# A change to a kernel

A Trainium2 kernel in Tile for eight cores. Each change is traced through the code before it is run; then its result is given, and at the end why.

## The inputs

From the reference program:

~~~python
kernel_name = 'mk_adj_ffn_d1_adj_r2_e0c368'
~~~

The reference program's inputs, by name, type and shape, before any split over the cores:

~~~text
x: bfloat16 [128, 64, 128]
adj: bfloat16 [64, 64]
L0_gnn_W1: bfloat16 [256, 128]
L0_gnn_b1: bfloat16 [256]
L0_gnn_g1: bfloat16 [256]
L0_gnn_be1: bfloat16 [256]
L0_gnn_W2: bfloat16 [128, 256]
L0_gnn_b2: bfloat16 [128]
L0_gnn_g2: bfloat16 [128]
L0_gnn_be2: bfloat16 [128]
L0_ffn_router_w: bfloat16 [8, 128]
L0_ffn_w1: bfloat16 [8, 341, 128]
L0_ffn_w2: bfloat16 [8, 128, 341]
L0_ffn_w3: bfloat16 [8, 341, 128]
~~~

## The kernel

This version passes the check below.

~~~python
import concourse.bass as bass
import concourse.tile as tile
from concourse import mybir
from concourse.libnrt import PhysicalAddress, fabric_of
from concourse.replica_groups import get_dma_mask_from_physical, logical_to_physical_core_id
BF = mybir.dt.bfloat16
F32 = mybir.dt.float32
AF = mybir.ActivationFunctionType
ALU = mybir.AluOpType
AX = mybir.AxisListType
ET = mybir.EngineType
EPS = 1e-5
TOK = 1024
NT = 8
E, H, C = 8, 341, 128
T, Q = 11, 31
NG = 2
KP = 124
NCH = NG * T
LAG = 7
def input_shard_spec():
    return {"x": (("core_a", "core_b", "hbm"), None, None)}
def kernel(tc, ins, outs):
    nc = tc.nc
    with (
        tc.sbuf_pool(name="const", bufs=1) as cp,
        tc.sbuf_pool(name="act", bufs=4) as wp,
        tc.psum_pool(name="ps", bufs=1) as pp,
        tc.manual_schedule(engines={ET.PE, ET.Activation, ET.DVE, ET.Pool, ET.SP}),
    ):
        body(tc, nc, ins, outs[0], cp, wp, pp)
def body(tc, nc, ins, out, cp, wp, pp):
    V, S, G, PE = nc.vector, nc.scalar, nc.gpsimd, nc.tensor
    group = [list(range(8))]
    def sb(shape, dt, name, pool=cp, **kw):
        return pool.tile(shape, dt, name=name, **kw)
    def psum(name, tag, dt):
        return pp.tile([128, 512 if dt is F32 else 1024], dt, name=name, tag=tag, bufs={"g": 6, "w": 1, "d": 1}[tag])
    def psg(name, dt=F32):
        return psum(name, "g", dt)
    def psw(name, dt=F32):
        return psum(name, "w", dt)
    def psd(name, dt=F32):
        return psum(name, "d", dt)
    x_tok = sb([128, NT, C], BF, "x_tok")
    a2 = sb([128, 64], BF, "a2")
    xr = ins["x"].rearrange("b n c -> (b n) c").rearrange("(t p) c -> p t c", p=128)
    w1n = sb([128, 2, 128], BF, "w1n")
    w2n = sb([128, 256], BF, "w2n")
    rwn = sb([8, 128], BF, "rwn")
    bn = sb([128, 6], BF, "bn")
    nat = {nm: sb([KP, NG, T * C], BF, nm + "nat") for nm in ("w1", "w3")}
    nat["w2"] = sb([C, E, H], BF, "w2nat")
    rank = nc.sync.partition_id()
    nc.sync.dma_start(out=x_tok[:, 0:4, :], in_=xr[:, 0:4, :])
    S.dma_start(out=a2[0:64, :], in_=ins["adj"][:, :])
    S.dma_start(out=a2[64:128, :], in_=ins["adj"][:, :])
    nc.sync.dma_start(out=x_tok[:, 4:8, :], in_=xr[:, 4:8, :])
    nc.sync.dma_start(out=w1n[:], in_=ins["L0_gnn_W1"].rearrange("(j p) c -> p j c", p=128))
    nc.sync.dma_start(out=w2n[:], in_=ins["L0_gnn_W2"][:, :])
    nc.sync.dma_start(out=rwn[:], in_=ins["L0_ffn_router_w"][:, :])
    for nm in ("w1", "w3"):
        nc.sync.dma_start(
            out=nat[nm][:],
            in_=ins["L0_ffn_" + nm].rearrange("e h c -> (e h c)").rearrange("(g p f) -> p g f", g=NG, p=KP))
    nc.sync.dma_start(out=nat["w2"][:], in_=ins["L0_ffn_w2"].rearrange("e c h -> c e h"))
    epsc = sb([128, 1], F32, "epsc")
    V.memset(epsc[:], EPS)
    warm = sb([128, 1], F32, "warm")
    S.activation(warm[:], epsc[:], AF.Sqrt)
    ones_f = sb([128, 128], F32, "ones_f")
    id_f = sb([128, 128], F32, "id_f")
    a32 = sb([128, 128], F32, "a32")
    G.memset(ones_f[:], 1.0)
    G.affine_select(out=id_f[:], in_=ones_f[:], compare_op=ALU.is_equal, fill=0.0, base=0,
                    pattern=[[-1, 128]], channel_multiplier=1)
    G.memset(a32[:], 0.0)
    jmat = sb([128, 1], BF, "jmat")
    V.memset(jmat[:], 1.0 / C)
    ident = sb([128, 128], BF, "ident")
    V.tensor_copy(ident[:], id_f[:])
    offd = sb([128, 128], F32, "offd")
    V.tensor_scalar(offd[:], id_f[:], -1.0, 1.0, ALU.mult, ALU.add)
    cmat = sb([128, 128], BF, "cmat")
    V.tensor_scalar(cmat[:], id_f[:], -1.0 / C, None, ALU.add)
    for b in (slice(0, 64), slice(64, 128)):
        G.tensor_tensor(a32[b, b], a2[b, :], id_f[b, b], ALU.add)
    dg = psg("dg")
    PE.matmul(dg[:, 0:1], lhsT=a32[:], rhs=ones_f[:, 0:1], start=True, stop=True)
    st = sb([128, NT, 6], F32, "st")
    mv = sb([128, NT, 2], F32, "mv")
    rstd = sb([128, NT], F32, "rstd")
    nmr = sb([128, NT], F32, "nmr")
    xh = sb([128, NT, C], BF, "xh")
    def ln_stats(t):
        V.bn_stats(st[:, t, :], x_tok[:, t, :])
    def ln_aggr(t):
        V.bn_aggr(mv[:, t, :], st[:, t, :])
    def ln_sqrt(hf):
        sl = slice(4 * hf, 4 * hf + 4)
        S.activation(rstd[:, sl], mv[:, sl, 1], AF.Sqrt, bias=epsc[:, 0:1], scale=1.0)
    def ln_rec(hf):
        sl = slice(4 * hf, 4 * hf + 4)
        V.reciprocal(rstd[:, sl], rstd[:, sl])
        V.scalar_tensor_tensor(nmr[:, sl], mv[:, sl, 0], -1.0, rstd[:, sl], ALU.mult, ALU.mult)
    def ln_apply(t, eng):
        if eng is S:
            S.activation(xh[:, t, :], x_tok[:, t, :], AF.Identity, bias=nmr[:, t:t + 1], scale=rstd[:, t:t + 1])
        else:
            V.tensor_scalar(xh[:, t, :], x_tok[:, t, :], mv[:, t, 0:1], rstd[:, t:t + 1], ALU.subtract, ALU.mult)
    junk = sb([128, 128], F32, "junk")
    rsum = sb([128, 1], F32, "rsum")
    dinv = sb([128, 1], F32, "dinv")
    ahs = sb([128, 128], F32, "ahs")
    ahT = sb([128, 128], BF, "ahT")
    for t in range(4):
        ln_stats(t)
    for t in range(4):
        ln_aggr(t)
    ln_sqrt(0)
    ln_stats(4)
    ln_rec(0)
    ln_apply(2, S)
    ln_stats(5)
    V.scalar_tensor_tensor(junk[:], a32[:], 1.0, offd[:], ALU.mult, ALU.mult, accum_out=rsum[:])
    S.activation(dinv[:], dg[:, 0:1], AF.Sqrt, bias=rsum[:, 0:1], scale=1.0)
    ln_stats(6)
    ln_stats(7)
    V.reciprocal(dinv[:], dinv[:])
    G.tensor_scalar(ahs[:], a32[:], dinv[:, 0:1], None, ALU.mult)
    for t in range(4, 8):
        ln_aggr(t)
    ln_sqrt(1)
    ln_apply(3, S)
    ln_apply(0, V)
    ln_rec(1)
    ln_apply(1, V)
    ln_apply(4, V)
    ln_apply(6, S)
    G.dma_start(out=bn[:, 0:2], in_=ins["L0_gnn_g1"].rearrange("(j p) -> p j", p=128))
    G.dma_start(out=bn[:, 2:4], in_=ins["L0_gnn_be1"].rearrange("(j p) -> p j", p=128))
    G.dma_start(out=bn[:, 4:5], in_=ins["L0_gnn_g2"].rearrange("(j p) -> p j", p=128))
    G.dma_start(out=bn[:, 5:6], in_=ins["L0_gnn_be2"].rearrange("(j p) -> p j", p=128))
    sel = sb([32, 32, Q], BF, "sel")
    G.tensor_copy(sel[:], id_f[0:32, 0:32].unsqueeze(2).to_broadcast([32, 32, Q]))
    ahT_ps = psw("ahT_ps")
    wt_ps = psg("wt_ps", BF)
    xT_ps = psd("xT_ps", BF)
    for t in range(4):
        PE.transpose(xT_ps[:, t * 128:(t + 1) * 128], x_tok[:, t, :], ident[:])
    for j in range(2):
        PE.transpose(wt_ps[:, j * 128:(j + 1) * 128], w1n[:, j, :], ident[:])
    for j in range(2):
        PE.transpose(wt_ps[:, 256 + j * 128:256 + (j + 1) * 128], w2n[:, j * 128:(j + 1) * 128], ident[:])
    PE.transpose(ahT_ps[:, 0:128], ahs[:], id_f[:])
    V.tensor_scalar(ahT[:], ahT_ps[:, 0:128], dinv[:, 0:1], None, ALU.mult)
    ln_apply(5, V)
    ln_apply(7, S)
    for t in range(4, 8):
        PE.transpose(xT_ps[:, t * 128:(t + 1) * 128], x_tok[:, t, :], ident[:])
    PE.transpose(wt_ps[:, 512:520], rwn[:], ident[0:8, 0:8])
    w12T = sb([128, 520], BF, "w12T")
    aggT = sb([128, TOK], BF, "aggT")
    V.tensor_copy(w12T[:], wt_ps[:, 0:520])
    for hf in range(2):
        ag = psg(f"ag{hf}")
        for t in range(4):
            PE.matmul(ag[:, t * 128:(t + 1) * 128], lhsT=xh[:, hf * 4 + t, :], rhs=ahT[:], start=True, stop=True)
        S.copy(aggT[:, hf * 512:(hf + 1) * 512], ag[:])
    xT = sb([128, 2, 512], BF, "xT")
    def reorder(eng, dst, src, **kw):
        d = dst.rearrange("c (a b p) -> c a p b", a=2, b=2)
        s = src.rearrange("c (a p b) -> c a p b", a=2, b=2)
        if kw:
            eng.activation(d, s, AF.Identity, **kw)
        else:
            eng.copy(d, s)
    wT = {"w1": sb([128, NCH, KP], BF, "w1T"), "w3": sb([128, NCH, KP], BF, "w3T"), "w2": sb([KP, NCH, C], BF, "w2T")}
    def wtrans(nm, j0, ps):
        n = min(8, NCH - j0)
        w, rows = (C, KP) if nm == "w2" else (KP, 128)
        for i in range(n):
            g, t = divmod(j0 + i, T)
            if nm == "w2":
                PE.transpose(ps[0:KP, i * w:(i + 1) * w], w2p[:, j0 + i, :, :].rearrange("c e q -> c (e q)"), ident[:])
            else:
                PE.transpose(ps[:, i * w:(i + 1) * w], nat[nm][:, g, t * C:(t + 1) * C], ident[0:KP, 0:KP])
        def evac(eng, a=0, b=n):
            d = wT[nm][:, j0 + a:j0 + b, :].rearrange("p a b -> p (a b)")
            (S.copy if eng is S else V.tensor_copy)(d, ps[0:rows, a * w:b * w])
        return evac
    h_ps = [[None, None], [None, None]]
    st1 = sb([128, 2, 2, 6], F32, "st1")
    for nh in range(2):
        for j in range(2):
            p = psg(f"h{j}{nh}")
            PE.matmul(p[:], lhsT=w12T[:, j * 128:(j + 1) * 128], rhs=aggT[:, nh * 512:(nh + 1) * 512],
                      start=True, stop=True)
            V.bn_stats(st1[:, j, nh, :], p[:])
            h_ps[j][nh] = p
    def exchange(src, n, name):
        rcv = sb([128, 8, n], F32, name)
        with tc.collective(replica_groups=group, shared_outs=[rcv[:]], sems=1, stream=name) as cc:
            inc = cc.remote_dma_broadcast_einops(rcv[:], src, remote_sem=cc.sems[0], repeat="R p f -> S p R f")
            cc.wait_inc(cc.sems[0], inc, acquire=[rcv[:]])
        return rcv
    for hf in range(2):
        reorder(S, xT[:, hf, :], xT_ps[:, hf * 512:(hf + 1) * 512])
    wtrans("w1", 0, psg("tp0", BF))(S)
    wtrans("w1", 8, psw("tp1", BF))(S)
    ev = wtrans("w1", 16, psd("tp2", BF))
    r1 = exchange(st1[:].rearrange("p a b c -> p (a b c)"), 24, "bn1")
    ev(V)
    bnf = sb([128, 6], F32, "bnf")
    V.tensor_copy(bnf[:], bn[:])
    w2p = sb([C, NCH, 4, Q], BF, "w2p")
    for g in range(NG):
        G.tensor_copy(w2p[:, g * T:(g + 1) * T, :, :],
                      nat["w2"][:, 4 * g:4 * g + 4, :].rearrange("c e (q t) -> c t e q", t=T))
    mv1 = sb([128, 2, 2], F32, "mv1")
    s1 = sb([128, 2], F32, "s1")
    nm1 = sb([128, 1], F32, "nm1")
    sh1 = sb([128, 1], F32, "sh1")
    nsh1 = sb([128, 1], F32, "nsh1")
    for j in range(2):
        V.bn_aggr(mv1[:, j, :], r1[:, :, 12 * j:12 * j + 12])
    S.activation(s1[:], mv1[:, :, 1], AF.Sqrt, bias=epsc[:, 0:1], scale=1.0)
    V.tensor_scalar(nm1[:], mv1[:, 0, 0:1], -1.0, None, ALU.mult)
    V.reciprocal(s1[:], s1[:])
    V.tensor_tensor(s1[:], s1[:], bnf[:, 0:2], ALU.mult)
    V.scalar_tensor_tensor(nsh1[:], mv1[:, 1, 0:1], s1[:, 1:2], bnf[:, 3:4], ALU.mult, ALU.subtract)
    S.activation(sh1[:], nm1[:], AF.Identity, bias=bnf[:, 2:3], scale=s1[:, 0:1])
    u = sb([128, 2, TOK], BF, "u")
    for nh in range(2):
        sl = slice(nh * 512, (nh + 1) * 512)
        S.activation(u[:, 0, sl], h_ps[0][nh][:], AF.Relu, bias=sh1[:, 0:1], scale=s1[:, 0:1])
        V.tensor_scalar(u[:, 1, sl], h_ps[1][nh][:], s1[:, 1:2], nsh1[:, 0:1], ALU.mult, ALU.max)
    ob = sb([128, 2, 512], BF, "ob")
    st2 = sb([128, 2, 6], F32, "st2")
    mvl = sb([128, 2], F32, "mvl")
    nml = sb([128, 1], F32, "nml")
    o_ps = []
    for nh in range(2):
        p = psg(f"o{nh}")
        for j in range(2):
            PE.matmul(p[:], lhsT=w12T[:, 256 + j * 128:256 + (j + 1) * 128],
                      rhs=u[:, j, nh * 512:(nh + 1) * 512], start=(j == 0), stop=(j == 1))
        V.bn_stats(st2[:, nh, :], p[:])
        o_ps.append(p)
    xc = []
    for hf in range(2):
        p = psg(f"xc{hf}")
        PE.matmul(p[:], lhsT=cmat[:], rhs=xT[:, hf, :], start=True, stop=False)
        xc.append(p)
    r2 = exchange(st2[:].rearrange("p a b -> p (a b)"), 12, "bn2")
    V.bn_aggr(mvl[:], st2[:].rearrange("p a b -> p (a b)"))
    V.tensor_scalar(nml[:], mvl[:, 0:1], -1.0, None, ALU.mult)
    for nh in range(2):
        reorder(S, ob[:, nh, :], o_ps[nh][:], bias=nml[:, 0:1], scale=1.0)
    wtrans("w3", 0, psw("tp3", BF))(V)
    ev_w3_8 = wtrans("w3", 8, psd("tp4", BF))
    mv2 = sb([128, 2], F32, "mv2")
    s2 = sb([128, 1], F32, "s2")
    dm = sb([128, 1], F32, "dm")
    t2 = sb([128, 1], F32, "t2")
    t2b = sb([128, 1], BF, "t2b")
    cms = sb([128, 128], BF, "cms")
    ct2 = sb([128, 1], F32, "ct2")
    V.bn_aggr(mv2[:], r2[:].rearrange("p a b -> p (a b)"))
    S.activation(s2[:], mv2[:, 1:2], AF.Sqrt, bias=epsc[:, 0:1], scale=1.0)
    V.tensor_tensor(dm[:], mvl[:, 0:1], mv2[:, 0:1], ALU.subtract)
    V.reciprocal(s2[:], s2[:])
    V.tensor_tensor(s2[:], s2[:], bnf[:, 4:5], ALU.mult)
    V.tensor_scalar(cms[:], cmat[:], s2[:, 0:1], None, ALU.mult)
    V.scalar_tensor_tensor(t2b[:], dm[:], s2[:, 0:1], bnf[:, 5:6], ALU.mult, ALU.add)
    ct_ps = psg("ct_ps")
    PE.matmul(xc[0][:], lhsT=cms[:], rhs=ob[:, 0, :], start=False, stop=True)
    PE.matmul(ct_ps[:, 0:1], lhsT=cmat[:], rhs=t2b[:], start=True, stop=True)
    PE.matmul(xc[1][:], lhsT=cms[:], rhs=ob[:, 1, :], start=False, stop=True)
    V.tensor_copy(ct2[:], ct_ps[:, 0:1])
    ev_w3_8(V)
    wtrans("w3", 16, psw("tp5", BF))(V)
    sq = [sb([128, 512], BF, f"sq{hf}") for hf in range(2)]
    rs = sb([128, 8], F32, "rs")
    rb = sb([128, 8], BF, "rb")
    xhT = sb([128, 2, 512], BF, "xhT")
    rB = [None, None]
    vr = [None, None]
    def ln2_var(hf):
        S.activation(sq[hf][:], xc[hf][:], AF.Square, bias=ct2[:, 0:1], scale=1.0)
        vr[hf] = psg("vr0") if hf == 0 else psw("vr1")
        for t in range(4):
            PE.matmul(vr[hf][:, t:t + 1], lhsT=sq[hf][:, t * 128:(t + 1) * 128], rhs=jmat[:], start=True, stop=True)
    def ln2_sqrt(hf):
        sl = slice(4 * hf, 4 * hf + 4)
        S.activation(rs[:, sl], vr[hf][:, 0:4], AF.Sqrt, bias=epsc[:, 0:1], scale=1.0)
    def ln2_apply(hf):
        sl = slice(4 * hf, 4 * hf + 4)
        with nc.allow_low_precision("scale of a bf16 activation"):
            V.reciprocal(rb[:, sl], rs[:, sl])
        rB[hf] = psg("rB0") if hf == 0 else psd("rB1")
        for t in range(4):
            PE.matmul(rB[hf][:, t * 128:(t + 1) * 128], lhsT=rb[:, 4 * hf + t:4 * hf + t + 1].to_broadcast([128, 128]),
                      rhs=ident[:], start=True, stop=True)
    def ln2_out(hf):
        V.tensor_copy(rBs[:, hf, :], rB[hf][:])
        V.scalar_tensor_tensor(xhT[:, hf, :], xc[hf][:], ct2[:, 0:1], rBs[:, hf, :], ALU.add, ALU.mult)
    rBs = sb([128, 2, 512], BF, "rBs")
    ln2_var(0)
    ln2_sqrt(0)
    ln2_apply(0)
    ln2_var(1)
    ln2_sqrt(1)
    zb = sb([128, 1], F32, "zb")
    S.activation(zb[:], rs[:, 7:8], AF.Silu, scale=0.0)
    ln2_out(0)
    ln2_apply(1)
    ln2_out(1)
    lgs, m8, d, th, den, ex, mk, em = ([sb([128, 4, 8], F32, f"{n}{h}") for h in range(2)]
                                       for n in ("lgs", "m8", "d", "th", "den", "ex", "mk", "em"))
    gt = [sb([128, 4, 8], BF, f"gt{h}") for h in range(2)]
    z, s12 = ([sb([128, 4, 1], F32, f"{n}{h}") for h in range(2)] for n in ("z", "s12"))
    gtT = [sb([32, 128], BF, f"gtT{h}") for h in range(2)]
    gB = sb([KP, 2, NG, 512], BF, "gB")
    bc = lambda a: a.to_broadcast([128, 4, 8])
    def gates_logits(h):
        lg = psw(f"lg{h}")
        for t in range(4):
            PE.matmul(lg[:, t * 8:(t + 1) * 8], lhsT=xhT[:, h, t * 128:(t + 1) * 128],
                      rhs=w12T[:, 512:520], start=True, stop=True)
        return lg
    def gates_a(h, lg):
        V.tensor_copy(lgs[h][:], lg[:, 0:32].rearrange("p (t e) -> p t e", e=8))
        for t in range(4):
            V.max(m8[h][:, t, :], lgs[h][:, t, :])
        V.tensor_tensor(d[h][:], lgs[h][:], bc(m8[h][:, :, 0:1]), ALU.subtract)
        S.activation(th[h][:], d[h][:], AF.Tanh, bias=zb[:, 0:1], scale=0.5)
        V.tensor_tensor(mk[h][:], lgs[h][:], bc(m8[h][:, :, 1:2]), ALU.is_ge)
    def gates_b(h):
        V.tensor_scalar(den[h][:], th[h][:], -1.0, 1.0, ALU.mult, ALU.add)
        V.reciprocal(den[h][:], den[h][:])
        V.scalar_tensor_tensor(ex[h][:], th[h][:], 1.0, den[h][:], ALU.add, ALU.mult)
        V.tensor_tensor(em[h][:], ex[h][:], mk[h][:], ALU.mult)
        V.tensor_reduce(z[h][:, :, 0], ex[h][:], AX.X, ALU.add)
        V.tensor_reduce(s12[h][:, :, 0], em[h][:], AX.X, ALU.add)
        V.scalar_tensor_tensor(s12[h][:], z[h][:], 1e-9, s12[h][:], ALU.mult, ALU.add)
        V.reciprocal(s12[h][:], s12[h][:])
        V.tensor_tensor(gt[h][:], em[h][:], bc(s12[h][:]), ALU.mult)
    def gates_t(h):
        tp = psw(f"gtT_ps{h}", BF)
        PE.transpose(tp[0:32, 0:128], gt[h][:].rearrange("p t e -> p (t e)"), ident[:])
        V.tensor_copy(gtT[h][:], tp[0:32, 0:128])
    def gates_c(h, g, eng):
        gp = psg(f"gp{h}{g}")
        for t in range(4):
            k = t * 8 + 4 * g
            PE.matmul(gp[0:KP, t * 128:(t + 1) * 128], lhsT=sel[:, k:k + 4, :].rearrange("p a b -> p (a b)"),
                      rhs=gtT[h][:], start=True, stop=True)
        (S.copy if eng is S else V.tensor_copy)(gB[:, h, g, :], gp[0:KP, :])
    x1T = sb([128, 2, 512], BF, "x1T")
    def resid(hf):
        G.tensor_scalar(x1T[:, hf, :], ob[:, hf, :], s2[:, 0:1], t2[:, 0:1], ALU.mult, ALU.add)
        G.tensor_tensor(x1T[:, hf, :], x1T[:, hf, :], xT[:, hf, :], ALU.add)
    y = {}
    vv, hg = {}, {}
    seq = [(hf, j) for hf in range(2) for j in range(NCH)]
    NB = LAG + 5
    def up(hf, j, copy, mul):
        p1 = psg(f"p1_{hf}_{j}")
        PE.matmul(p1[0:KP, :], lhsT=wT["w1"][:, j, :], rhs=xhT[:, hf, :], start=True, stop=True)
        p3 = psg(f"p3_{hf}_{j}")
        PE.matmul(p3[0:KP, :], lhsT=wT["w3"][:, j, :], rhs=xhT[:, hf, :], start=True, stop=True)
        s = sb([KP, 512], BF, "s", wp, bufs=6)
        S.activation(s[:], p1[0:KP, :], AF.Silu)
        h3 = p3
        if copy:
            h3 = sb([KP, 512], BF, "h3", wp, bufs=6)
            S.copy(h3[:], p3[0:KP, :])
        v = sb([KP, 512], BF, "v", wp, bufs=NB)
        def fin():
            mul.tensor_tensor(v[:], h3[0:KP, :], s[:], ALU.mult)
            vv[hf, j] = v
        return fin
    def gate(i):
        hf, j = seq[i]
        w = sb([KP, 512], BF, "hgt", wp, bufs=NB)
        eng = V if i % 5 in (1, 3) or i >= 2 * NCH - 3 else G
        eng.tensor_tensor(w[:], vv.pop((hf, j))[:], gB[:, hf, j // T, :], ALU.mult)
        hg[hf, j] = w
    ybank = lambda hf, t: (y[hf][t // 2 if hf else 0], (t % 2 if hf else t) * 128)
    def down(hf, j, t):
        b, o = ybank(hf, t)
        PE.matmul(b[:, o:o + 128], lhsT=hg[hf, j][:, t * 128:(t + 1) * 128], rhs=wT["w2"][:, j, :],
                  start=(j == 0 and o == 0), stop=False, skip_group_check=True)
    def down_x(hf, t):
        b, o = ybank(hf, t)
        PE.matmul(b[:, o:o + 128], lhsT=x1T[:, hf, t * 128:(t + 1) * 128], rhs=ident[:],
                  start=False, stop=True, skip_group_check=True)
    yo = [sb([128, 512], BF, f"yo{hf}") for hf in range(2)]
    gath = sb([128, 8, 2, 512], BF, "gath")
    rank0 = lambda arm: arm.logical - arm.logical % 8
    orow = out.rearrange("b n c -> (b n) c").rearrange("(r h a p b) c -> h a p r (b c)", r=8, h=2, a=2, b=2)
    def finish(hf, a0, a1):
        cs = slice(a0 * 256, a1 * 256)
        S.copy(yo[hf][:, cs], y[hf][a0][:, 0:(a1 - a0) * 256])
        g = gath[:, :, hf, cs]
        with tc.collective(replica_groups=group, shared_outs=[g], sems=1, stream=f"out{hf}{a0}") as cc:
            for arm in tc.SwitchCoreId([ET.Pool], n=128):
                r = arm.logical % 8
                dst = PhysicalAddress.from_phys(logical_to_physical_core_id(rank0(arm)))
                if r == 0:
                    cc.wait_entry_barrier(synchronizes=[g])
                    cc.wait_inc(cc.sems[0], sum(
                        get_dma_mask_from_physical(logical_to_physical_core_id(arm.logical + k), arm.pa.phys).bit_count()
                        for k in range(1, 8)), acquire=[g])
                else:
                    cc.remote_dma(g[:, r, :], yo[hf][:, cs], remote_sem=cc.sems[0], pid=dst.pnc, routing_id=dst.rid,
                                  dma_engine_mask=get_dma_mask_from_physical(arm.pa.phys, dst.phys))
        with tc.If(rank == 0):
            for a in range(a0, a1):
                ca = slice(a * 256, (a + 1) * 256)
                nc.sync.dma_start(out=orow[hf, a][:, 0:1, :], in_=yo[hf][:, ca].unsqueeze(1))
                nc.sync.dma_start(out=orow[hf, a][:, 1:8, :], in_=gath[:, 1:8, hf, ca])
    done = 0
    fin_prev = None
    for i, (hf, j) in enumerate(seq):
        copy = i in (0, 2, 4, 6) or (i > 8 and i % 4 == 2)
        fin = up(hf, j, copy, G if i in (2, 6) else V)
        if i == 0:
            gates_a(0, gates_logits(0))
        if i == 1:
            gates_b(0)
            wtrans("w2", 0, psw("tpw20", BF))(S)
        if i == 2:
            V.scalar_tensor_tensor(t2[:], dm[:], s2[:, 0:1], bnf[:, 5:6], ALU.mult, ALU.add)
        if fin_prev:
            fin_prev()
        fin_prev = fin
        if i == 4:
            gates_t(0)
            gates_c(0, 0, S)
        if i == 5:
            gates_c(0, 1, S)
            gates_a(1, gates_logits(1))
        if i == 6:
            gates_b(1)
            wtrans("w2", 8, psw("tpw21", BF))(S)
        if i == 8:
            resid(0)
            wtrans("w2", 16, psw("tpw22", BF))(S)
        if i == 12:
            gates_t(1)
            gates_c(1, 0, S)
            gates_c(1, 1, S)
        if i == 20:
            resid(1)
        while i >= 5 and done < min(i - 1, 2 * i - 9):
            gate(done)
            done += 1
        if i >= LAG:
            k = seq[i - LAG]
            if k == (0, 0):
                y[0] = [psd("y0")]
            if k == (1, 0):
                y[1] = [psw("y1a"), psd("y1b")]
            for t in range(4):
                down(*k, t)
            if k == (0, NCH - 1):
                for t in range(4):
                    down_x(0, t)
                finish(0, 0, 2)
    fin_prev()
    while done < 2 * NCH:
        gate(done)
        done += 1
    for j in range(NCH - LAG, NCH - 3):
        for t in range(4):
            down(1, j, t)
    for t in range(4):
        for j in range(NCH - 3, NCH):
            down(1, j, t)
        down_x(1, t)
        if t % 2:
            finish(1, t // 2, t // 2 + 1)
~~~

## The check

Each version is built for the chip and then run in the instruction-level simulator with its race detector on. The run must end, and the outputs must be finite and agree with the reference within bounds. A version can fail by a data race, a semaphore race, a deadlock, NaN or inf, wrong values, a read of memory that it has not written, or a refusal by the build. The simulator fills memory that was never written with NaN and refuses most reads of bytes that still belong to an earlier tile. Tile gives a tile its slot at its first write; tiles of one tag take their slots in the order in which the code first writes them, while other ready work may be reordered; a deadlock over slots is found when the kernel is built. The race detector takes semaphore waits and drains, with what follows from them, as order. Queue order serves between TensorE's matmuls and transposes, except in the row-tile case below; on another engine it does not order a compute instruction's write after an earlier compute instruction's read, whatever the distance. It also counts as data races, when nothing orders them, two engines on one PSUM bank and 32-partition quadrant, reads included; two matmuls from different row tiles of one tiling mode into one bank and quadrant; and two Pool instructions in which different Q7 cores both read or both write the same 16 partitions, the cores being counted from each operand's start partition. A wait on an engine's compute instruction covers its earlier compute instructions. Most reads of SBUF or PSUM bytes last written under another tensor's name are refused, padding included.

## Change 1, to the kernel above

~~~diff
--- before.py
+++ after.py
@@ -17,7 +17,7 @@
 NG = 2
 KP = 124
 NCH = NG * T
-LAG = 7
+LAG = 5
 def input_shard_spec():
     return {"x": (("core_a", "core_b", "hbm"), None, None)}
 def kernel(tc, ins, outs):
@@ -51,7 +51,6 @@
     bn = sb([128, 6], BF, "bn")
     nat = {nm: sb([KP, NG, T * C], BF, nm + "nat") for nm in ("w1", "w3")}
     nat["w2"] = sb([C, E, H], BF, "w2nat")
-    rank = nc.sync.partition_id()
     nc.sync.dma_start(out=x_tok[:, 0:4, :], in_=xr[:, 0:4, :])
     S.dma_start(out=a2[0:64, :], in_=ins["adj"][:, :])
     S.dma_start(out=a2[64:128, :], in_=ins["adj"][:, :])
@@ -64,6 +63,7 @@
             out=nat[nm][:],
             in_=ins["L0_ffn_" + nm].rearrange("e h c -> (e h c)").rearrange("(g p f) -> p g f", g=NG, p=KP))
     nc.sync.dma_start(out=nat["w2"][:], in_=ins["L0_ffn_w2"].rearrange("e c h -> c e h"))
+    rank = nc.sync.partition_id()
     epsc = sb([128, 1], F32, "epsc")
     V.memset(epsc[:], EPS)
     warm = sb([128, 1], F32, "warm")
@@ -71,6 +71,8 @@
     ones_f = sb([128, 128], F32, "ones_f")
     id_f = sb([128, 128], F32, "id_f")
     a32 = sb([128, 128], F32, "a32")
+    mhalf = sb([128, 4], F32, "mhalf")
+    V.memset(mhalf[:], -0.5)
     G.memset(ones_f[:], 1.0)
     G.affine_select(out=id_f[:], in_=ones_f[:], compare_op=ALU.is_equal, fill=0.0, base=0,
                     pattern=[[-1, 128]], channel_multiplier=1)
@@ -107,7 +109,7 @@
         if eng is S:
             S.activation(xh[:, t, :], x_tok[:, t, :], AF.Identity, bias=nmr[:, t:t + 1], scale=rstd[:, t:t + 1])
         else:
-            V.tensor_scalar(xh[:, t, :], x_tok[:, t, :], mv[:, t, 0:1], rstd[:, t:t + 1], ALU.subtract, ALU.mult)
+            eng.tensor_scalar(xh[:, t, :], x_tok[:, t, :], mv[:, t, 0:1], rstd[:, t:t + 1], ALU.subtract, ALU.mult)
     junk = sb([128, 128], F32, "junk")
     rsum = sb([128, 1], F32, "rsum")
     dinv = sb([128, 1], F32, "dinv")
@@ -118,23 +120,23 @@
     for t in range(4):
         ln_aggr(t)
     ln_sqrt(0)
+    V.scalar_tensor_tensor(junk[:], a32[:], 1.0, offd[:], ALU.mult, ALU.mult, accum_out=rsum[:])
+    S.activation(dinv[:], dg[:, 0:1], AF.Sqrt, bias=rsum[:, 0:1], scale=1.0)
     ln_stats(4)
     ln_rec(0)
+    ln_apply(1, G)
     ln_apply(2, S)
     ln_stats(5)
-    V.scalar_tensor_tensor(junk[:], a32[:], 1.0, offd[:], ALU.mult, ALU.mult, accum_out=rsum[:])
-    S.activation(dinv[:], dg[:, 0:1], AF.Sqrt, bias=rsum[:, 0:1], scale=1.0)
+    V.reciprocal(dinv[:], dinv[:])
     ln_stats(6)
+    V.tensor_scalar(ahs[:], a32[:], dinv[:, 0:1], None, ALU.mult)
     ln_stats(7)
-    V.reciprocal(dinv[:], dinv[:])
-    G.tensor_scalar(ahs[:], a32[:], dinv[:, 0:1], None, ALU.mult)
     for t in range(4, 8):
         ln_aggr(t)
     ln_sqrt(1)
     ln_apply(3, S)
     ln_apply(0, V)
     ln_rec(1)
-    ln_apply(1, V)
     ln_apply(4, V)
     ln_apply(6, S)
     G.dma_start(out=bn[:, 0:2], in_=ins["L0_gnn_g1"].rearrange("(j p) -> p j", p=128))
@@ -206,13 +208,21 @@
         return rcv
     for hf in range(2):
         reorder(S, xT[:, hf, :], xT_ps[:, hf * 512:(hf + 1) * 512])
+    rwc_ps = psw("rwc_ps")
+    PE.matmul(rwc_ps[:, 0:8], lhsT=cmat[:], rhs=w12T[:, 512:520], start=True, stop=True)
+    rwf = sb([128, 8], F32, "rwf")
+    rwb = sb([128, 2, 8], BF, "rwb")
+    r1 = exchange(st1[:].rearrange("p a b c -> p (a b c)"), 24, "bn1")
+    V.tensor_copy(rwf[:], rwc_ps[:, 0:8])
     wtrans("w1", 0, psg("tp0", BF))(S)
+    ev = wtrans("w1", 16, psd("tp2", BF))
     wtrans("w1", 8, psw("tp1", BF))(S)
-    ev = wtrans("w1", 16, psd("tp2", BF))
-    r1 = exchange(st1[:].rearrange("p a b c -> p (a b c)"), 24, "bn1")
     ev(V)
+    ev3 = [wtrans("w3", 0, psd("tp3", BF)), wtrans("w3", 8, psw("tp4", BF)), wtrans("w3", 16, psg("tp5", BF))]
+    V.tensor_copy(rwb[:, 0, :], rwf[:])
     bnf = sb([128, 6], F32, "bnf")
     V.tensor_copy(bnf[:], bn[:])
+    V.tensor_tensor(rwb[:, 1, :], rwf[:], rwb[:, 0, :], ALU.subtract)
     w2p = sb([C, NCH, 4, Q], BF, "w2p")
     for g in range(NG):
         G.tensor_copy(w2p[:, g * T:(g + 1) * T, :, :],
@@ -247,18 +257,26 @@
                       rhs=u[:, j, nh * 512:(nh + 1) * 512], start=(j == 0), stop=(j == 1))
         V.bn_stats(st2[:, nh, :], p[:])
         o_ps.append(p)
+    r2 = exchange(st2[:].rearrange("p a b -> p (a b)"), 12, "bn2")
+    ev3[0](S)
+    ev3[1](S)
     xc = []
     for hf in range(2):
         p = psg(f"xc{hf}")
         PE.matmul(p[:], lhsT=cmat[:], rhs=xT[:, hf, :], start=True, stop=False)
         xc.append(p)
-    r2 = exchange(st2[:].rearrange("p a b -> p (a b)"), 12, "bn2")
+    lg = psd("lg")
+    def logits(src, w, start):
+        for i in range(8):
+            for k in range(2):
+                PE.matmul(lg[:, i * 8:(i + 1) * 8], lhsT=src[:, i // 4, (i % 4) * 128:(i % 4 + 1) * 128],
+                          rhs=w[:, k, :], start=start and i == 0 and k == 0, stop=False, skip_group_check=True)
+    logits(xT, rwb, True)
     V.bn_aggr(mvl[:], st2[:].rearrange("p a b -> p (a b)"))
     V.tensor_scalar(nml[:], mvl[:, 0:1], -1.0, None, ALU.mult)
     for nh in range(2):
         reorder(S, ob[:, nh, :], o_ps[nh][:], bias=nml[:, 0:1], scale=1.0)
-    wtrans("w3", 0, psw("tp3", BF))(V)
-    ev_w3_8 = wtrans("w3", 8, psd("tp4", BF))
+    ev3[2](V)
     mv2 = sb([128, 2], F32, "mv2")
     s2 = sb([128, 1], F32, "s2")
     dm = sb([128, 1], F32, "dm")
@@ -266,6 +284,8 @@
     t2b = sb([128, 1], BF, "t2b")
     cms = sb([128, 128], BF, "cms")
     ct2 = sb([128, 1], F32, "ct2")
+    rsf = sb([128, 8], F32, "rsf")
+    rsb = sb([128, 2, 8], BF, "rsb")
     V.bn_aggr(mv2[:], r2[:].rearrange("p a b -> p (a b)"))
     S.activation(s2[:], mv2[:, 1:2], AF.Sqrt, bias=epsc[:, 0:1], scale=1.0)
     V.tensor_tensor(dm[:], mvl[:, 0:1], mv2[:, 0:1], ALU.subtract)
@@ -273,77 +293,62 @@
     V.tensor_tensor(s2[:], s2[:], bnf[:, 4:5], ALU.mult)
     V.tensor_scalar(cms[:], cmat[:], s2[:, 0:1], None, ALU.mult)
     V.scalar_tensor_tensor(t2b[:], dm[:], s2[:, 0:1], bnf[:, 5:6], ALU.mult, ALU.add)
+    G.tensor_scalar(rsf[:], rwf[:], s2[:, 0:1], None, ALU.mult)
+    G.tensor_copy(rsb[:, 0, :], rsf[:])
+    G.tensor_tensor(rsb[:, 1, :], rsf[:], rsb[:, 0, :], ALU.subtract)
+    V.scalar_tensor_tensor(t2[:], dm[:], s2[:, 0:1], bnf[:, 5:6], ALU.mult, ALU.add)
     ct_ps = psg("ct_ps")
+    ev2 = wtrans("w2", 0, psg("tpw20", BF))
+    ev2(S, 0, 4)
     PE.matmul(xc[0][:], lhsT=cms[:], rhs=ob[:, 0, :], start=False, stop=True)
     PE.matmul(ct_ps[:, 0:1], lhsT=cmat[:], rhs=t2b[:], start=True, stop=True)
     PE.matmul(xc[1][:], lhsT=cms[:], rhs=ob[:, 1, :], start=False, stop=True)
     V.tensor_copy(ct2[:], ct_ps[:, 0:1])
-    ev_w3_8(V)
-    wtrans("w3", 16, psw("tp5", BF))(V)
+    logits(ob, rsb, False)
+    PE.matmul(lg[:, 0:64].rearrange("p (t e) -> p t e", e=8), lhsT=t2b[:, 0:1].to_broadcast([128, 128]),
+              rhs=rwb[:, 0:1, :].to_broadcast([128, 8, 8]), start=False, stop=True, skip_group_check=True)
     sq = [sb([128, 512], BF, f"sq{hf}") for hf in range(2)]
-    rs = sb([128, 8], F32, "rs")
+    xcs = [sb([128, 512], F32, f"xcs{hf}") for hf in range(2)]
+    rs = sb([128, 4], F32, "rs")
+    rr = sb([128, 8], F32, "rr")
     rb = sb([128, 8], BF, "rb")
     xhT = sb([128, 2, 512], BF, "xhT")
+    vr = [None, None]
     rB = [None, None]
-    vr = [None, None]
     def ln2_var(hf):
-        S.activation(sq[hf][:], xc[hf][:], AF.Square, bias=ct2[:, 0:1], scale=1.0)
         vr[hf] = psg("vr0") if hf == 0 else psw("vr1")
         for t in range(4):
             PE.matmul(vr[hf][:, t:t + 1], lhsT=sq[hf][:, t * 128:(t + 1) * 128], rhs=jmat[:], start=True, stop=True)
-    def ln2_sqrt(hf):
-        sl = slice(4 * hf, 4 * hf + 4)
-        S.activation(rs[:, sl], vr[hf][:, 0:4], AF.Sqrt, bias=epsc[:, 0:1], scale=1.0)
-    def ln2_apply(hf):
-        sl = slice(4 * hf, 4 * hf + 4)
-        with nc.allow_low_precision("scale of a bf16 activation"):
-            V.reciprocal(rb[:, sl], rs[:, sl])
-        rB[hf] = psg("rB0") if hf == 0 else psd("rB1")
+    def ln2_bcast(hf):
+        rB[hf] = psg("rB0") if hf == 0 else psw("rB1")
         for t in range(4):
             PE.matmul(rB[hf][:, t * 128:(t + 1) * 128], lhsT=rb[:, 4 * hf + t:4 * hf + t + 1].to_broadcast([128, 128]),
                       rhs=ident[:], start=True, stop=True)
     def ln2_out(hf):
-        V.tensor_copy(rBs[:, hf, :], rB[hf][:])
-        V.scalar_tensor_tensor(xhT[:, hf, :], xc[hf][:], ct2[:, 0:1], rBs[:, hf, :], ALU.add, ALU.mult)
-    rBs = sb([128, 2, 512], BF, "rBs")
-    ln2_var(0)
-    ln2_sqrt(0)
-    ln2_apply(0)
-    ln2_var(1)
-    ln2_sqrt(1)
-    zb = sb([128, 1], F32, "zb")
-    S.activation(zb[:], rs[:, 7:8], AF.Silu, scale=0.0)
-    ln2_out(0)
-    ln2_apply(1)
-    ln2_out(1)
-    lgs, m8, d, th, den, ex, mk, em = ([sb([128, 4, 8], F32, f"{n}{h}") for h in range(2)]
-                                       for n in ("lgs", "m8", "d", "th", "den", "ex", "mk", "em"))
+        V.tensor_tensor(xhT[:, hf, :], rB[hf][:], xcs[hf][:], ALU.mult)
+    dd, m8, d, th, den, ex, mk, em, em2 = ([sb([128, 4, 8], F32, f"{n}{h}") for h in range(2)]
+                                       for n in ("dd", "m8", "d", "th", "den", "ex", "mk", "em", "em2"))
     gt = [sb([128, 4, 8], BF, f"gt{h}") for h in range(2)]
-    z, s12 = ([sb([128, 4, 1], F32, f"{n}{h}") for h in range(2)] for n in ("z", "s12"))
+    s12 = [sb([128, 4, 1], F32, f"s12{h}") for h in range(2)]
     gtT = [sb([32, 128], BF, f"gtT{h}") for h in range(2)]
     gB = sb([KP, 2, NG, 512], BF, "gB")
     bc = lambda a: a.to_broadcast([128, 4, 8])
-    def gates_logits(h):
-        lg = psw(f"lg{h}")
+    def gates_max(h):
+        l = lg[:, 32 * h:32 * h + 32].rearrange("p (t e) -> p t e", e=8)
         for t in range(4):
-            PE.matmul(lg[:, t * 8:(t + 1) * 8], lhsT=xhT[:, h, t * 128:(t + 1) * 128],
-                      rhs=w12T[:, 512:520], start=True, stop=True)
-        return lg
-    def gates_a(h, lg):
-        V.tensor_copy(lgs[h][:], lg[:, 0:32].rearrange("p (t e) -> p t e", e=8))
-        for t in range(4):
-            V.max(m8[h][:, t, :], lgs[h][:, t, :])
-        V.tensor_tensor(d[h][:], lgs[h][:], bc(m8[h][:, :, 0:1]), ALU.subtract)
+            V.max(m8[h][:, t, :], l[:, t, :])
+        V.tensor_tensor(dd[h][:], l, bc(m8[h][:, :, 0:1]), ALU.subtract)
+        V.tensor_tensor(mk[h][:], l, bc(m8[h][:, :, 1:2]), ALU.is_ge)
+    def gates_a(h):
+        V.tensor_tensor(d[h][:], dd[h][:], bc(rr[:, 4 * h:4 * h + 4].unsqueeze(2)), ALU.mult)
         S.activation(th[h][:], d[h][:], AF.Tanh, bias=zb[:, 0:1], scale=0.5)
-        V.tensor_tensor(mk[h][:], lgs[h][:], bc(m8[h][:, :, 1:2]), ALU.is_ge)
     def gates_b(h):
         V.tensor_scalar(den[h][:], th[h][:], -1.0, 1.0, ALU.mult, ALU.add)
         V.reciprocal(den[h][:], den[h][:])
         V.scalar_tensor_tensor(ex[h][:], th[h][:], 1.0, den[h][:], ALU.add, ALU.mult)
+        V.scalar_tensor_tensor(em2[h][:], mk[h][:], 1e-9, ex[h][:], ALU.add, ALU.mult)
         V.tensor_tensor(em[h][:], ex[h][:], mk[h][:], ALU.mult)
-        V.tensor_reduce(z[h][:, :, 0], ex[h][:], AX.X, ALU.add)
-        V.tensor_reduce(s12[h][:, :, 0], em[h][:], AX.X, ALU.add)
-        V.scalar_tensor_tensor(s12[h][:], z[h][:], 1e-9, s12[h][:], ALU.mult, ALU.add)
+        V.tensor_reduce(s12[h][:, :, 0], em2[h][:], AX.X, ALU.add)
         V.reciprocal(s12[h][:], s12[h][:])
         V.tensor_tensor(gt[h][:], em[h][:], bc(s12[h][:]), ALU.mult)
     def gates_t(h):
@@ -357,6 +362,8 @@
             PE.matmul(gp[0:KP, t * 128:(t + 1) * 128], lhsT=sel[:, k:k + 4, :].rearrange("p a b -> p (a b)"),
                       rhs=gtT[h][:], start=True, stop=True)
         (S.copy if eng is S else V.tensor_copy)(gB[:, h, g, :], gp[0:KP, :])
+    zb = sb([128, 1], F32, "zb")
+    vs = sb([128, 4], F32, "vs")
     x1T = sb([128, 2, 512], BF, "x1T")
     def resid(hf):
         G.tensor_scalar(x1T[:, hf, :], ob[:, hf, :], s2[:, 0:1], t2[:, 0:1], ALU.mult, ALU.add)
@@ -421,40 +428,58 @@
                 ca = slice(a * 256, (a + 1) * 256)
                 nc.sync.dma_start(out=orow[hf, a][:, 0:1, :], in_=yo[hf][:, ca].unsqueeze(1))
                 nc.sync.dma_start(out=orow[hf, a][:, 1:8, :], in_=gath[:, 1:8, hf, ca])
+    S.activation(sq[0][:], xc[0][:], AF.Square, bias=ct2[:, 0:1], scale=1.0)
+    for hf in range(2):
+        V.tensor_scalar(xcs[hf][:], xc[hf][:], ct2[:, 0:1], None, ALU.add)
+    ln2_var(0)
+    S.activation(rs[:], vr[0][:, 0:4], AF.Sqrt, bias=epsc[:, 0:1], scale=1.0)
+    S.activation(zb[:], rs[:, 3:4], AF.Silu, scale=0.0)
+    with nc.allow_low_precision("scale of a bf16 activation"):
+        V.reciprocal(rb[:, 0:4], rs[:])
+    ln2_bcast(0)
+    V.reciprocal(rr[:, 0:4], rs[:])
+    gates_max(0)
+    gates_a(0)
+    ln2_out(0)
+    resid(0)
+    S.activation(sq[1][:], xcs[1][:], AF.Square)
     done = 0
     fin_prev = None
     for i, (hf, j) in enumerate(seq):
-        copy = i in (0, 2, 4, 6) or (i > 8 and i % 4 == 2)
-        fin = up(hf, j, copy, G if i in (2, 6) else V)
+        copy = i in (0, 2, 4) or (i > 8 and i % 4 == 2)
+        fin = up(hf, j, copy, V)
         if i == 0:
-            gates_a(0, gates_logits(0))
-        if i == 1:
+            ln2_var(1)
             gates_b(0)
-            wtrans("w2", 0, psw("tpw20", BF))(S)
-        if i == 2:
-            V.scalar_tensor_tensor(t2[:], dm[:], s2[:, 0:1], bnf[:, 5:6], ALU.mult, ALU.add)
+            gates_t(0)
+            V.tensor_scalar(vs[:], vr[1][:, 0:4], EPS, None, ALU.add)
+            G.tensor_tensor(rr[:, 4:8], vs[:], mhalf[:], ALU.pow)
+            G.tensor_copy(rb[:, 4:8], rr[:, 4:8])
+            resid(1)
         if fin_prev:
             fin_prev()
         fin_prev = fin
+        if i == 1:
+            gates_c(0, 0, S)
+            gates_c(0, 1, S)
+        if i == 2:
+            gates_max(1)
+        if i == 3:
+            gates_a(1)
+            ev2(S, 4, 8)
+            ln2_bcast(1)
         if i == 4:
-            gates_t(0)
-            gates_c(0, 0, S)
-        if i == 5:
-            gates_c(0, 1, S)
-            gates_a(1, gates_logits(1))
+            ln2_out(1)
         if i == 6:
-            gates_b(1)
             wtrans("w2", 8, psw("tpw21", BF))(S)
         if i == 8:
-            resid(0)
+            gates_b(1)
             wtrans("w2", 16, psw("tpw22", BF))(S)
-        if i == 12:
+        if i == 10:
             gates_t(1)
             gates_c(1, 0, S)
             gates_c(1, 1, S)
-        if i == 20:
-            resid(1)
-        while i >= 5 and done < min(i - 1, 2 * i - 9):
+        while i >= 2 and done < min(i - 1, 2 * i - 3):
             gate(done)
             done += 1
         if i >= LAG:
~~~

### Trace

1. The hunks, in order.
- `LAG = 5`: shifts the `down` offsets. `NB = LAG + 5` makes the `v` and `hgt` rings 10 deep instead of 12.
- `rank` is read later on SP.
- `mhalf` [128,4] F32, memset by V.
- `ln_apply` takes Pool; `ln_apply(1, G)` comes earlier; the `junk`/`dinv`/`ahs` chain is reordered and `ahs` moves to V.
- New `rwc_ps` (tag w), `rwf`, `rwb`; `r1` exchange earlier; tp0 (g), tp2 (d), tp1 (w); all w3 transposes go early into tp3 (d), tp4 (w), tp5 (g).
- `r2` exchange earlier, w3 evacuations on S, new `lg` (d) accumulated by `logits`.
- `rsf`, `rsb` on Pool; `t2` earlier; `tpw20` (g) is evacuated in two halves.
- `xcs`, `rr`, `rs` [128,4]; `ln2_bcast` puts `rB1` in w; gates split into `gates_max`, `gates_a`, `gates_b`.
- Half-0 layernorm runs before the loop, half 1 inside it; gate, residual and w2 steps move to other trips.

2. LAG. At i=5, `k = seq[0]` needs `hg[0,0]`. `done < min(i - 1, 2 * i - 3)` gives 1 at i=2, 2 at i=3, 3 at i=4 and 4 at i=5. Gate(0) at i=2 pops `vv[0,0]`, which `fin_prev()` stored at i=1. At i=43 gates reach 42 and `down` handles seq index 38, which is (1,16). The tail runs `range(17, 19)` and then 19, 20, 21 per t, so none is missed. Between gate and `down` about four `hgt` tiles are live, against 10. This closes.

3. Early half. `ln_apply(1, G)` reads `mv` and `rstd` after `ln_rec(0)`, all in SBUF, as Pool requires. `dg` is read by S with `rsum` as bias, and `rsum` is written one V instruction earlier in the code. `ahs` on V reads `dinv` after the V reciprocal, and Tile supplies the waits. `a32` comes from Pool before it. This closes.

4. Tag d: xT_ps, tp2, tp3, lg, y0, y1b, one slot. tp2 follows the two `reorder` reads of xT_ps. tp3 follows `ev(V)`. lg follows `ev3[0](S)`, which stands before `logits(xT, rwb, True)`. y0 is first written at i=5, after `gates_max(1)` at i=2, the last reader of lg. y1b comes at i=27, after `finish(0, 0, 2)` at i=26 has copied y0. No read of an earlier tile stands behind a dependent of the later one.

5. Is lg's accumulation correct? One `start` sits on i=0, k=0. By the Trainium skill's PSUM page, that clears the bank's bits on the written quadrants. Later first writes to other columns therefore overwrite, and the second weight part adds. The `ob` and `t2b` terms add onto set bits, and V reads only after the last matmul. The algebra is (x + s2·ob + t2) times the centred router weight, then times rstd through `rr`. `cmat` is symmetric, so as `lhsT` it centres the weight over channels. The split `rwb[:, 0]`, `rwb[:, 1]` carries the rounding remainder. The values hold, with `t2b` multiplying only the high part, a small loss. `(mk + 1e-9) * ex` summed equals the old sum plus 1e-9·z.

6. Tag g, six slots. With h00, h10, h01, h11, tp0 and tp5 live, o0 can take tp0's slot after its S copy, or h00's after the `u` step. Later tp5, o0, o1, xc0, xc1 and tpw20 make six. `ct_ps` is first written after tpw20's transposes and needs tp5 or an o bank. `ev3[2](V)` and the S `reorder` reads stand earlier and do not need `ct_ps`. tpw20 stays until `ev2(S, 4, 8)` at i=3, leaving five slots. xc0 and xc1 are released by the Square and the `xcs` writes before the loop. At i=2, p3_1 waits for `fin` while p1_2 and p3_2 take two slots, so the demand fits. This closes.

7. Tag w, one slot. Order of first writes: ahT_ps, rwc_ps, tp1, tp4, vr1, gtT_ps0, rB1, tpw21, tpw22, gtT_ps1, y1a. rwc_ps is freed by `V.tensor_copy(rwf[:], rwc_ps[:, 0:8])` before tp1. tp1 is freed by its S copy and tp4 by `ev3[1](S)`, ahead of vr1. The remaining question is vr1 to gtT_ps0, both at i=0.

8. The i=0 lines in code order: `ln2_var(1)`, `gates_b(0)`, `gates_t(0)`, then `V.tensor_scalar(vs[:], vr[1][:, 0:4], EPS, None, ALU.add)`. `ln2_var(1)` gives vr1 the only w slot. `gates_t(0)` takes `tp = psw("gtT_ps0", BF)`, and its PE transpose is that tile's first write, so it needs vr1 released. The only reader of vr1 is the `vs` instruction. Inside `gates_t(0)`, ahead of `vs`, V has `V.tensor_copy(gtT[h][:], tp[0:32, 0:128])`, which waits for the transpose. The cycle is: transpose waits for `vs` to free the bank, `vs` stands behind the `gtT` copy on V, and the copy waits for the transpose.

9. Could the order be escaped? `vs` itself needs only vr1, so a scheduler free to move V work could hoist it. But the kernel opens `tc.manual_schedule(engines={ET.PE, ET.Activation, ET.DVE, ET.Pool, ET.SP})`, which names DVE and PE; read by its name, the written order is the order on those engines. VectorE's queue is strict FIFO by the Trainium skill's TensorE page, so nothing passes the blocked copy at run time. The old code read vr1 with S, in `ln2_sqrt(1)`, before any next w tile was written, so the inversion is new. What `manual_schedule` does inside is not printed, and that is the remaining doubt.

10. The remaining places. `rB1` at i=3 follows the `gtT` copy, and `ln2_out(1)` at i=4 frees it for tpw21 at i=6. The w2 columns from `ev2(S, 4, 8)` come at i=3, before `down` of j=4 at i=9; j=8 is used at i=13, after the i=6 copy. `zb` is written before `gates_a(0)`. `t2` is written before both `resid` calls. The Pool `ALU.pow` takes SBUF operands `vs` and `mhalf`, both written; the Trainium skill does not say whether Pool has that operation. `ln2_out` takes one PSUM input and one SBUF input, and `gates_max` reads only lg from PSUM.

11. Weighing. Values, accumulation and the other slot chains close. The w slot at i=0 forms a cycle on every run if V keeps the written order, and it would be found while the kernel is built, before any output exists. The forecast is a deadlock over the w slot between vr1 and gtT_ps0.

Verdict before the run: it deadlocks (chance of passing: 20 in 100).

### Result

The version deadlocked.

~~~text
concourse.bass_interp.DeadlockException: Deadlock detected!
Tile gtT_ps0_529 (needed by I-530, InstMatmult from kernel.py::356) is waiting for a slot of tag 'w' of pool 'ps' (bufs=1); all of that tag's slots are held by vr1_516.
If the tiles on a line above must be live at the same time, raise bufs= for their tag or give some of them another tag.
Core 0, ins I-531, InstTensorCopy from kernel.py::357 deadlocked waiting for instruction I-530, InstMatmult from kernel.py::356 to complete in instruction I-531
Core 0, ins I-532, InstTensorScalarPtr from kernel.py::455 deadlocked waiting for instruction I-531, InstTensorCopy from kernel.py::357 to start in instruction I-532
Core 0, ins I-533, InstTensorTensor from kernel.py::456 deadlocked waiting for instruction I-532, InstTensorScalarPtr from kernel.py::455 to complete in instruction I-533
Core 0, ins I-534, InstTensorCopy from kernel.py::457 deadlocked waiting for instruction I-533, InstTensorTensor from kernel.py::456 to complete in instruction I-534
Core 0, ins I-535, InstTensorScalarPtr from kernel.py::369 deadlocked waiting for instruction I-534, InstTensorCopy from kernel.py::457 to start in instruction I-535
Core 0, ins I-536, InstTensorTensor from kernel.py::370 deadlocked waiting for instruction I-535, InstTensorScalarPtr from kernel.py::369 to complete in instruction I-536
Core 0, ins I-538, InstMatmult from kernel.py::377 deadlocked waiting for instruction I-530, InstMatmult from kernel.py::356 to start in instruction I-538
Core 0, ins I-540, InstMatmult from kernel.py::379 deadlocked waiting for instruction I-538, InstMatmult from kernel.py::377 to start in instruction I-540
Core 0, ins I-542, InstActivation from kernel.py::381 deadlocked waiting for instruction I-538, InstMatmult from kernel.py::377 to complete in instruction I-542
Core 0, ins I-544, InstTensorTensor from kernel.py::388 deadlocked waiting for
~~~

## Trying a fix

Step 8 already found it. I-530, the `gtT_ps0` transpose, waits for the one slot of tag w, held by `vr1_516`. I-532, the `vs` read of vr1, waits behind I-531, the gtT copy, which waits for I-530. The `vs` line must precede `gates_t(0)`. Printed dump cut.

~~~diff
--- before.py
+++ after.py
@@ -452,6 +452,6 @@
             ln2_var(1)
             gates_b(0)
+            V.tensor_scalar(vs[:], vr[1][:, 0:4], EPS, None, ALU.add)
             gates_t(0)
-            V.tensor_scalar(vs[:], vr[1][:, 0:4], EPS, None, ALU.add)
             G.tensor_tensor(rr[:, 4:8], vs[:], mhalf[:], ALU.pow)
             G.tensor_copy(rb[:, 4:8], rr[:, 4:8])
~~~

With `vs` ahead of the gtT copy on V, vr1 is released by an instruction that needs only its own matmuls, and the transpose can take the bank. The next w tiles, rB1 and tpw21, each follow the last reader of the one before. No tile or slot is added. What remains is whatever the deadlock hid: `ALU.pow` on Pool, the rounding of the split router weights, or a race in the moved steps. Chance of passing: 82 in 100.

The patched version passed the check.

The patched version passed: the deadlock is gone, and no fault that it hid showed, `ALU.pow` on Pool and the split router weights included. It was not run on a chip. The patch cures the fault for the check. It removes no instruction and keeps the rest of change 1; the gtT copy now stands behind the `vs` read on V. No other place to mend showed.

## Why change 1 failed

The rule comes from the message and the check: a tile of a one-slot tag gets its slot only once the earlier tile's readers are done, and here a reader was queued behind an instruction that depends on the later tile.

In the kernel before the change, `ln2_sqrt(1)` read `vr1` on the scalar engine directly after `ln2_var(1)`, before any later `w` tile was written.

On a chip. The build stops while the instructions are being ordered, so no program exists and nothing reaches a chip.

The trace in hindsight. Step 8 decided it: its three links match the message, with the reader of `vr1` taken from the code. Step 9's doubt about `manual_schedule` is settled for this engine: I-532 waits for I-531 to start.

One detail is wrong, without effect on the forecast: step 1 puts the w3 evacuations on S, but the third is `ev3[2](V)`, as step 6 has it. In step 2, "gates reach 42" holds as a count: at i = 43 the bound is min(42, 83) = 42, so the last gate made is index 41. Step 6 does not list `vr0` and `rB0`, which also pass through tag `g` before the loop; the patched version passed with them there.

The doubt in step 10 about Pool's `ALU.pow` is settled for the build and the simulator, since the patched version passed with it.

To carry over. When a change under a manual schedule adds or moves a tile of a one-slot tag, or a reader of one, check that every reader of the tile before it is written ahead of any instruction on that reader's engine that waits, directly or through other instructions, for the new tile.
